# Group-normed outlook attention followed by shifted-window attention over 56x56 feature maps

A Trainium2 kernel in raw Bass, and a series of changes to it. Each change is traced through the code, then its result is given.

The kernel loops over 16 images; each image passes through 7 chunks of outlook attention and then 8 rows of windows with softmax attention. Every engine runs its own program, and counting semaphores, most of whose waits carry the offset `ONE`, order them against each other. In an outlook chunk PE replicates the weights into PSUM banks 5 to 7, and DVE multiplies them with `vpad` into `prod` and `ptail`. Pool sums the first `own[h]` products into `psum_p`, DVE sums the others into `ptail`, Pool adds the two into `y0`, and PE projects `y0` in the next chunk, or after the loop for the last one. In the window part SP spreads the keys from `ks` into `kbd` by DMA, and PE's `scores` wait for these DMAs on `k_in`.

## The inputs

The reference program's inputs, by name, type and shape:

~~~text
x: float32 [16, 56, 56, 192]
L0_conv_W_attn: float32 [192, 54]
L0_conv_b_attn: float32 [54]
L0_conv_W_v: float32 [192, 192]
L0_conv_b_v: float32 [192]
L0_conv_W_proj: float32 [192, 192]
L0_conv_b_proj: float32 [192]
L1_conv_qkv_weight: float32 [576, 192]
L1_conv_qkv_bias: float32 [576]
L1_conv_proj_weight: float32 [192, 192]
L1_conv_proj_bias: float32 [192]
L1_conv_rel_pos_bias_table: float32 [169, 12]
~~~

## The kernel

This version passes the check below. Parts that the changes do not touch are left out, as marked.

~~~python
from contextlib import ExitStack
import numpy as np
import concourse.bass as bass
from concourse import mybir
F32 = mybir.dt.float32
BF16 = mybir.dt.bfloat16
ALU = mybir.AluOpType
ACT = mybir.ActivationFunctionType
AX = mybir.AxisListType
B, H, W, C = 16, 56, 56, 192
HALF = C // 2
EPS = 1e-5
GROUP = C // 32
OHEADS, KK = 6, 9
LOGITS = OHEADS * KK
LP = 66
HK = LOGITS // 2
SPLITS = 3
ROWS = 8
CHUNKS = H // ROWS
CT = ROWS * W
TT = 112
NT = CT // TT
REPS = 2 * KK
PROJECT_SLOTS = (7, 8, 9, 11, 12, 14)
RING = 6
PADD = 6
OWN = (6, 5)
OWN_LAST = (5, 4)
TAILS = 2 * (KK - 1) - sum(OWN)
TAILS_LAST = 2 * (KK - 1) - sum(OWN_LAST)
WS, SHIFT = 7, 3
NH, HD = 12, 16
NW = W // WS
N = WS * WS
RT = NW * N
PAIRS = NW // 2
SLOT = 64
HH = NH // 2
NTAB = 2 * WS - 1
XP = W + SHIFT
ONE = 1
QKV = 8
STEP_TILES = ((0, 1, 2), (3, 4, 5), (6, 7), ())
G1_BANK, G2_BANK = 0, 6
TURN_LAST = 0
BDMA = HH
def mixer(nc, x, wa, ba, wv, bv, wp, bp, wqkv, bqkv, wo, bo, table, sel_in, gmat_in, mask_in, out):
    ctx = ExitStack()
    with ctx:
        def sb(name, shape, dt=F32):
            return ctx.enter_context(nc.sbuf_tensor(name, shape, dt))
        def sem(name):
            return ctx.enter_context(nc.semaphore(name))
# ... lines 55 to 86 left out
        ssh = sb("ssh", [TT, NT * LOGITS])
        sex = sb("sex", [TT, NT * LOGITS])
        ssum = sb("ssum", [TT, NT * OHEADS])
        srec = sb("srec", [TT, NT * OHEADS])
        sa = sb("sa", [TT, NT * LOGITS])
        srest = sb("srest", [TT, NT * LOGITS])
        asp = sb("asp", [TT, NT * 2, SPLITS, HK], BF16)
        at = sb("at", [HK * SPLITS, 2 * 2 * CT], BF16)
        prod = sb("prod", [HALF, RING, CT])
        ptail = sb("ptail", [HALF, 3, CT])
        psum_p = sb("psum_p", [HALF, CT])
        y0 = sb("y0", [HALF, 2, CT])
        xw = sb("xw", [HALF, 2, 2, RT])
        xr = sb("xr", [HALF, 2, 2, RT])
        qs = sb("qs", [HALF, 2, 2, RT + SLOT - N])
        ks = sb("ks", [HALF, 2, RT])
        kbd = sb("kbd", [HALF, 2, 2, HH, RT // 2])
        vs = sb("vs", [2 * N, PAIRS, 2, C])
        vbd = sb("vbd", [2 * N, 2, NW, C])
        ts_ = sb("ts_", [128, 2, NH * N])
        ps_ = sb("ps_", [128, 2, NH * N])
        mx = sb("mx", [128, 2, NH])
        sm = sb("sm", [128, 2, NH])
        rc = sb("rc", [128, 2, NH])
        pt = sb("pt", [2 * N, 2, NH // 2, 2, N])
        yt = sb("yt", [HALF, 2, 2, RT])
        ot = sb("ot", [TT, PAIRS, C])
        P = ctx.enter_context(nc.psum_tensor("P", [128, 8, 512], F32))
        wn = prod[:, :, :].rearrange("p a b -> p (a b)")[:, 0:6 * C].rearrange("p (a b) -> p a b", a=6)
        wno = ptail[:, 0, 0:2 * C].rearrange("p (a b) -> p a b", a=2)
        rel_raw = ts_[:, 0, :].rearrange("p (k h) -> p k h", h=NH)
        mask_s = ps_[:, 0, 0:4 * N].rearrange("p (v k) -> p v k", v=4)
        consts_in = sem("consts_in"); rel_in = sem("rel_in")
        zeroed = sem("zeroed"); rel_zero = sem("rel_zero"); idents = sem("idents"); w_cast = sem("w_cast")
        w_turned = sem("w_turned"); w_kept = sem("w_kept"); bout_mm = sem("bout_mm"); bout_ok = sem("bout_ok")
        rel_ok = sem("rel_ok"); wscaled = sem("wscaled")
        x_in = [sem("x_in0"), sem("x_in1")]
        x_turned = sem("x_turned"); x_kept = sem("x_kept"); x_stat = sem("x_stat")
        g_agg = sem("g_agg"); g_table = sem("g_table"); g_mean = sem("g_mean"); g_dev = sem("g_dev"); g_sq = sem("g_sq")
# ... lines 126 to 148 left out
        def x_load(sp, i, c, slot):
            src = x[bass.ds(i * (H * W) + c * CT, CT), :].rearrange("(t p) n -> p t n", p=TT)
            return sp.dma_start(xin[:, slot, :, :], src)
        NCONST = 20
        def tails(i, G):
            return TAILS * G + (TAILS_LAST - TAILS) * i
        @block.sync
        def _(sp):
# ... lines 157 to 160 left out
            sp.dma_start(wn, wqkv.rearrange("(b p) n -> p b n", p=HALF)).then_inc(consts_in, 16)
            sp.dma_start(wno, wo.rearrange("(b p) n -> p b n", p=HALF)).then_inc(consts_in, 16)
            sp.dma_start(wa_s[:], wa.rearrange("(h p) n -> p h n", p=HALF)).then_inc(consts_in, 16)
            sp.dma_start(wv_s[:], wv.rearrange("(h p) n -> p h n", p=HALF)).then_inc(consts_in, 16)
# ... lines 165 to 175 left out
            for s in range(2):
                for r in range(WS):
# ... lines 178 to 180 left out
                    dst = ts_[p0:p0 + WS, 0, :].rearrange("p (a b) -> p a b", a=WS)
                    sp.dma_start(dst, src).then_inc(rel_in, 16)
            for c in range(CHUNKS):
                if c >= 2:
                    sp.wait_ge(x_turned, ONE + 2 * (c - 1))
                x_load(sp, 0, c, c % 2).then_inc(x_in[c % 2], 16)
            with sp.Fori(0, B) as i:
# ... lines 188 to 191 left out
                def spread_k(w, d):
                    R = NW * i + w
                    made = sp.to_reg(ONE + QKV * R + 2)
                    used = sp.to_reg(ONE + 2 * PAIRS * R
                                     + (0 if isinstance(w, int) and w == 0 else 4 * d + 4 - 2 * PAIRS))
                    sp.wait_ge(qkv_kept, made)
                    sp.wait_ge(sc_mm, used)
                    for m in range(HH):
                        sp.dma_start(kbd[HD * m:HD * m + HD, d, :, m, :],
                                     ks[HD * m:HD * m + HD, :, d * (RT // 2):(d + 1) * (RT // 2)]
                                     ).then_inc(k_in[d], 16)
                def spread_v(w, par):
                    R = NW * i + w
# ... lines 205 to 212 left out
                def store(w, p):
                    R = NW * i + w
# ... lines 215 to 219 left out
                    sp.dma_start(out[bass.ds(i * (H * W) + row * W, n), :], ot[0:n, p, :]
                                 ).then_inc(out_in[p], 16)
                def row_dmas(w, par, first, last, loads):
                    if not last:
                        spread_k(w + 1, 0)
# ... lines 225 to 230 left out
                    if not last:
                        spread_v(w + 1, 1 - par)
                    if not first:
                        store(w - 1, 2)
                    if loads:
                        sp.wait_ge(x_turned, ONE + 2 * (CHUNKS * (i + 1) + w))
                        x_load(sp, after, w + 1, 1 - par).then_inc(x_in[1 - par], 16)
                    if not first:
                        store(w - 1, 3)
                spread_k(0, 0)
                spread_k(0, 1)
                spread_v(0, 0)
                row_dmas(0, 0, True, False, False)
                with sp.Fori(0, NW // 2 - 2) as u:
                    row_dmas(2 * u + 1, 1, False, False, True)
                    row_dmas(2 * u + 2, 0, False, False, True)
                row_dmas(NW - 3, 1, False, False, True)
                row_dmas(NW - 2, 0, False, False, False)
                row_dmas(NW - 1, 1, False, True, False)
                for p in range(PAIRS):
# ... lines 251 to 256 left out
        def _(pe):
# ... lines 258 to 274 left out
            pe.wait_ge(w_cast, 1)
            def stay_warm(n, bank=7):
                for _ in range(n):
                    mm(P[:, bank, :], identb[:], junk[:], start=True, stop=True)
            def group_means(g, bank):
                pe.wait_ge(g_agg, ONE + 3 * (g + 1))
                mm(P[0:HALF, bank, 0:2], gmat[:], mv[:, :, 0], start=True, stop=True).then_inc(g_mean, 1)
            def group_variances(g, bank):
                pe.wait_ge(g_sq, ONE + g + 1)
                mm(P[0:HALF, bank, 2:4], gmat[:], gsq[:], start=True, stop=True).then_inc(g_var, 1)
# ... lines 285 to 301 left out
            def turn_logits(G):
# ... lines 303 to 307 left out
                last.then_inc(l_turned, 1)
            def turn_weights(G):
                pe.wait_ge(sp_low, ONE + G + 1)
                pe.wait_ge(a_kept, ONE + G)
                bank = P[0:HK * SPLITS, 4, :].bitcast(BF16)
                for h in range(2):
                    for t in range(NT):
                        last = turn(bank[:, h * CT + t * TT:h * CT + (t + 1) * TT],
                                    asp[:, 2 * t + h, :, :].rearrange("p s k -> p (s k)"),
                                    identb[0:TT, 0:TT])
                last.then_inc(a_turned, 1)
            def first_logits(G):
                logits(G, 0)
                logits(G, 1)
            def first_values(G):
                values(G, 0, 0)
                values(G, 0, 1)
                turn_logits(G)
            def first_weights(G, between=(None,) * 3):
                for n in range(3):
                    if n < 2:
                        values(G, 1, n)
                    if between[n]:
                        between[n]()
                stay_warm(8)
                turn_weights(G)
                stay_warm(6)
            for c in range(CHUNKS):
                slot = c % 2
                pe.wait_ge(x_in[slot], ONE + 16 * (c // 2 + 1))
                for h in range(2):
                    if c > 0:
                        pe.wait_ge(x_kept, ONE + 2 * (c - 1) + h + 1)
# ... lines 341 to 349 left out
            with pe.Fori(0, B) as i:
                def project(G, c, m, part):
# ... lines 352 to 354 left out
                    else:
                        if m == 0:
                            pe.wait_ge(padd_ok, ONE + 2 * PADD * G + PADD * part)
                        last = mm(P[0:HALF, m, 0:CT], wp_s[:, part - 1, m * HALF:(m + 1) * HALF],
                                  y0[:, part - 1, :], start=False, stop=(part == 2))
                        if part == 2:
                            last.then_inc(o_mm, 1)
                def outlook(c, first, last_chunk):
                    G = CHUNKS * i + c
                    side = []
                    def prepare_next():
                        return [lambda: (logits(G + 1, 0), logits(G + 1, 1)),
                                lambda: (pe.wait_ge(x1_kept, ONE + (2 * G if first else 2 * G - 2)),
                                         values(G + 1, 0, 0)),
                                lambda: turn_logits(G + 1), lambda: values(G + 1, 0, 1),
                                lambda: values(G + 1, 1, 0), lambda: values(G + 1, 1, 1)]
                    if not last_chunk:
                        side += prepare_next()
                    if not first:
                        for m in range(2):
                            for part in range(3):
                                def step(m=m, part=part):
                                    if part == 0:
                                        if not last_chunk:
                                            pe.wait_ge(v_kept, ONE + 2 * (G + 1) + m + 1)
                                    project(G - 1, c - 1, m, part)
                                slot = PROJECT_SLOTS[3 * m + part]
                                side += [None] * (slot - len(side)) + [step]
                    side += [None] * (REPS - len(side))
                    if not last_chunk:
                        side[13] = lambda: turn_weights(G + 1)
                    filler = range(6 if first or last_chunk else 15, REPS)
                    if not first:
                        pe.wait_ge(prod_ok, ONE + REPS * G - 2)
                        stay_warm(5, 5)
                    pe.wait_ge(a_kept, ONE + G + 1)
                    par = (c % 2) * 2 * CT
                    for h in range(2):
                        src = at[:, bass.ds(par + h * CT, CT)]
                        for k in range(KK):
                            n = h * KK + k
                            if n >= 3:
                                pe.wait_ge(prod_ok, ONE + REPS * G + n - 2)
                            elif first:
                                pe.wait_ge(prod_ok, ONE + REPS * G)
                            else:
                                pe.wait_ge(prod_ok, ONE + REPS * G + n - 2)
                            if n in filler:
                                stay_warm(1, 5 + n % 3)
                            mm(P[0:HALF, 5 + n % 3, 0:CT], sel[:, k, :], src, start=True, stop=True
                               ).then_inc(rep_mm, 1)
                            if side[n]:
                                side[n]()
# ... lines 408 to 414 left out
                for part in range(3):
                    if part == 2:
                        pe.wait_ge(prod_ok, ONE + REPS * (G0 + CHUNKS))
                        stay_warm(16)
                    for m in range(2):
                        project(G0 + CHUNKS - 1, CHUNKS - 1, m, part)
                stay_warm(6)
                group_means(2 * i + 1, G2_BANK)
                stay_warm(3)
                group_variances(2 * i + 1, G2_BANK)
                stay_warm(10)
                def qkv(w, par, j):
                    R = NW * i + w
                    if j == 0:
                        pe.wait_ge(xw_ok, ONE + 2 * R + 2)
                    if j >= 2:
                        pe.wait_ge(qkv_kept, ONE + QKV * R + j - 1)
                    elif not (isinstance(w, int) and w == 0):
                        pe.wait_ge(qkv_kept, ONE + QKV * R + j - 1)
                        if not (isinstance(w, int) and w == 1):
                            pe.wait_ge(x_kept, ONE + 2 * (CHUNKS * (i + 1) + w - 3) + j + 1)
                    for h in range(2):
                        if j < 4:
                            col = C * (1 - j // 2) + (j % 2) * HALF
                            last = mm(P[0:HALF, j % 2, 0:RT], wt[:, h, col:col + HALF], xw[:, par, h, :],
                                      start=(h == 0), stop=(h == 1))
                        else:
                            p = j - 4
                            last = mm(P[0:2 * N, j % 2, 0:C], xw[:, par, h, p * 2 * N:(p + 1) * 2 * N],
                                      wt[:, h, 2 * C:3 * C], start=(h == 0), stop=(h == 1))
                    last.then_inc(qkv_mm, 1)
                def scores(w, par, p):
                    R = NW * i + w
                    Q = PAIRS * R + p
                    if p % 2 == 0:
                        pe.wait_ge(k_in[p // 2], ONE + 16 * BDMA * (R + 1))
                    if p == 0:
                        pe.wait_ge(qkv_kept, ONE + QKV * R + 4)
                    for h in range(2):
                        if not (isinstance(w, int) and w == 0 and p == 0):
                            pe.wait_ge(t_add, ONE + 2 * Q + h - 1)
                        for s in range(2):
                            win = 2 * p + s
                            col = (win * N) % (RT // 2)
                            last = mm(P[s * SLOT:(s + 1) * SLOT, 2 + h, 0:HH * N],
                                      qs[:, par, h, win * N:win * N + SLOT],
                                      kbd[:, p // 2, h, :, col:col + N], start=True, stop=True)
                        last.then_inc(sc_mm, 1)
                def turn_probs(w, p):
                    Q = PAIRS * (NW * i + w) + p
# ... lines 465 to 473 left out
                def attend(w, par, p):
                    R = NW * i + w
                    Q = PAIRS * R + p
# ... lines 477 to 488 left out
                def project_out(w, par, p):
                    R = NW * i + w
# ... lines 491 to 502 left out
                def turn_next(w, par, half, last_row):
                    R = NW * i + w
# ... lines 505 to 511 left out
                def window_row(w, par, first, last_row, half=None):
                    for p in range(PAIRS):
                        turn_probs(w, p)
                        if p < 2:
                            scores(w, par, p + 2)
                        elif not last_row:
                            scores(w + 1, 1 - par, p - 2)
                        if not last_row:
                            for j in STEP_TILES[p]:
                                qkv(w + 1, 1 - par, j)
                        if p == (TURN_LAST if last_row else PAIRS - 1) and not first:
                            turn_next(w, par, half, last_row)
                        if last_row and p == 1:
                            pe.wait_ge(x_kept, ONE + 2 * CHUNKS * (i + 2))
                            group_means(2 * i + 2, G1_BANK)
                        if last_row and p == 2:
                            group_variances(2 * i + 2, G1_BANK)
                        if last_row and p == 3:
                            pe.wait_ge(t_add, ONE + 2 * PAIRS * NW * (i + 1))
                            stay_warm(7, 1)
                            first_logits(CHUNKS * (i + 1))
                        elif last_row:
                            if p == 0:
                                pe.wait_ge(x_kept, ONE + 2 * CHUNKS * (i + 2))
                            stay_warm(3, 1)
                        if first and p >= 2:
                            stay_warm(2 if p == 2 else 8)
                        attend(w, par, p)
                        if last_row and p == 3:
                            first_values(CHUNKS * (i + 1))
                        if not first:
                            project_out(w - 1, 1 - par, p)
                for j in range(QKV):
                    qkv(0, 0, j)
                scores(0, 0, 0)
                scores(0, 0, 1)
                stay_warm(20)
                window_row(0, 0, True, False)
                with pe.Fori(0, NW // 2 - 1) as u:
                    window_row(2 * u + 1, 1, False, False, u)
                    window_row(2 * u + 2, 0, False, False, u)
                window_row(NW - 1, 1, False, True, NW // 2 - 1)
                project_out(NW - 1, 1, 0)
                first_weights(CHUNKS * (i + 1), (
                    lambda: project_out(NW - 1, 1, 1),
                    lambda: project_out(NW - 1, 1, 2),
# ... lines 558 to 560 left out
        def _(act):
# ... lines 562 to 569 left out
                else:
                    ins = go(wot[:, :, (b - 6) * HALF:(b - 5) * HALF], src, ACT.Copy)
                ins.then_inc(w_kept, 1)
            def load_table(n, func):
                act.wait_ge(g_table, ONE + n)
                go(table_t[:], eps_s[:], func).then_inc(g_table, 1)
            def deviation(g, bank):
                act.wait_ge(g_var, ONE + g + 1)
                go(gstd[:], P[0:HALF, bank, 2:4], ACT.Sqrt, bias=eps_s[:]).then_inc(g_std, 1)
            act.wait_ge(zeroed, 9)
            act.wait_ge(wscaled, 1)
            act.wait_ge(bout_ok, 1)
            def keep_x(image, c):
                for h in range(2):
                    act.wait_ge(x_turned, ONE + 2 * (CHUNKS * image + c) + h + 1)
                    go(xa[:, h, bass.ds(c * ROWS, ROWS), 0:W],
                       P[0:HALF, h, 0:CT].rearrange("p (r n) -> p r n", n=W), ACT.Copy).then_inc(x_kept, 1)
            def normalize(G, c):
                for h in range(2):
                    if h == 0:
# ... lines 590 to 593 left out
            def keep_logits(G):
                act.wait_ge(l_mm, ONE + G + 1)
                act.wait_ge(l_turned, ONE + G)
                go(lg[0:LOGITS, :], P[0:LOGITS, 2, 0:CT], ACT.Identity, bias=ba_s[:]).then_inc(l_kept, 1)
            def keep_values(G, c, m):
                act.wait_ge(v_mm, ONE + 2 * G + m + 1)
                go(vpad[:, m, bass.ds(c * ROWS + 1, ROWS), 1:W + 1],
                   P[0:HALF, m, 0:CT].rearrange("p (r n) -> p r n", n=W), ACT.Identity,
                   bias=bias[:, 0, m:m + 1]).then_inc(v_kept, 1)
            def exps(G):
                act.wait_ge(s_sub, ONE + G + 1)
                act.wait_ge(s_norm, ONE + G)
                go(sex[:], ssh[:], ACT.Exp).then_inc(s_exp, 1)
            by_half = lambda ap: ap.rearrange("p (n k) -> p n k", k=HK)
            def split_hi(G):
                act.wait_ge(s_norm, ONE + G + 1)
                act.wait_ge(a_turned, ONE + G)
                go(asp[:, :, 0, :], by_half(sa[:]), ACT.Copy).then_inc(sp_hi, 1)
            def split_mid(G):
                act.wait_ge(sp_rest, ONE + G + 1)
                go(asp[:, :, 1, :], by_half(srest[:]), ACT.Copy).then_inc(sp_mid, 1)
            def keep_weights(G, c, clamp):
                act.wait_ge(a_turned, ONE + G + 1)
                act.wait_ge(rep_mm, ONE + (REPS * G if clamp else REPS * (G - 1)))
                go(at[:, bass.ds((c % 2) * 2 * CT, 2 * CT)],
                   P[0:HK * SPLITS, 4, :].bitcast(BF16)[:, 0:2 * CT], ACT.Copy).then_inc(a_kept, 1)
            def first_norm(image, G):
                act.wait_ge(g_ready, ONE + 2 * (2 * image + 1))
                normalize(G, 0)
                load_table(4 * image + 1, ACT.Exp)
            def first_weights(G, between=(None,) * 4):
                exps(G)
                if between[0]:
                    between[0]()
                split_hi(G)
                keep_values(G, 0, 0)
                if between[1]:
                    between[1]()
                split_mid(G)
                keep_values(G, 0, 1)
                for other in between[2:]:
                    if other:
                        other()
                normalize(G + 1, 1)
                keep_weights(G, 0, True)
            for c in range(CHUNKS):
                keep_x(0, c)
            load_table(0, ACT.Sqrt)
            deviation(0, G1_BANK)
            first_norm(0, 0)
            keep_logits(0)
            first_weights(0)
            with act.Fori(0, B) as i:
# ... lines 647 to 652 left out
                def outlook(c, first, last_chunk):
                    G = CHUNKS * i + c
                    if not last_chunk:
                        keep_logits(G + 1)
                        keep_values(G + 1, c + 1, 0)
                        exps(G + 1)
                        keep_values(G + 1, c + 1, 1)
                        split_hi(G + 1)
                        split_mid(G + 1)
                        if not (isinstance(c, int) and c == CHUNKS - 2):
                            normalize(G + 2, c + 2)
                    if not first:
                        keep_x1(G - 1, c - 1)
                    if not last_chunk:
                        keep_weights(G + 1, c + 1, first)
# ... lines 668 to 678 left out
                act.wait_ge(x1_wrap, ONE + 4 * i + 2)
                for h in range(2):
                    go(xa[:, h, H:XP, :], xa[:, h, 0:SHIFT, :], ACT.Copy).then_inc(x1_wrap, 1)
                deviation(2 * i + 1, G2_BANK)
                load_table(4 * i + 3, ACT.Exp)
                def keep_qkv(w, par, j):
                    R = NW * i + w
                    act.wait_ge(qkv_mm, ONE + QKV * R + j + 1)
                    if j == 0:
                        for d in range(2):
                            act.wait_ge(k_in[d], ONE + 16 * BDMA * R)
                    if j == 4:
                        act.wait_ge(v_in, ONE + 64 * R)
                    h = j % 2
                    if j < 2:
                        ins = go(ks[:, h, :], P[0:HALF, h, 0:RT], ACT.Identity, bias=bias[:, 3, h:h + 1])
                    elif j < 4:
                        ins = go(qs[:, par, h, 0:RT], P[0:HALF, h, 0:RT], ACT.Identity, bias=bias[:, 6, h:h + 1])
                    else:
                        dst = vs[:, j - 4, :, :].rearrange("p a (c e d) -> p a c e d", e=2, d=HD)
# ... lines 699 to 702 left out
                def exp_pair(w, p):
                    Q = PAIRS * (NW * i + w) + p
# ... lines 705 to 708 left out
                def keep_probs(w, p):
                    Q = PAIRS * (NW * i + w) + p
# ... lines 711 to 717 left out
                def keep_residual(w, p):
                    R = NW * i + w
                    n = min(TT, RT - TT * p)
                    act.wait_ge(out_mm, ONE + PAIRS * R + p + 1)
                    act.wait_ge(out_in[p], ONE + 16 * R)
                    go(ot[0:n, p, :], P[0:n, 7, C:2 * C], ACT.Copy).then_inc(res_kept, 1)
                def window_row(w, par, first, last_row):
                    for p in range(PAIRS):
                        if p < 3:
                            exp_pair(w, p + 1)
                        elif not last_row:
                            exp_pair(w + 1, 0)
                        keep_probs(w, p)
                        if not last_row:
                            for j in STEP_TILES[p]:
                                keep_qkv(w + 1, 1 - par, j)
                        if p == (TURN_LAST if last_row else PAIRS - 1) and not first:
                            act.wait_ge(xr_ok, ONE + 2 * (NW * i + w + 1))
                            keep_x(i + 1, w - 1)
                        if last_row and p == 2:
                            load_table(4 * i + 4, ACT.Sqrt)
                            deviation(2 * i + 2, G1_BANK)
                        if last_row and p == 3:
                            first_norm(i + 1, CHUNKS * (i + 1))
                            keep_logits(CHUNKS * (i + 1))
                        if not first:
                            keep_residual(w - 1, p)
# ... lines 745 to 755 left out
        def _(dve):
# ... lines 757 to 775 left out
            def deviate(g, bank):
# ... lines 777 to 780 left out
                dve.wait_ge(g_dev, ONE + 3 * g + 2)
                tt(gdev[:], gdev[:], gdev[:], ALU.mult).then_inc(g_dev, 1)
                dve.wait_ge(g_dev, ONE + 3 * g + 3)
                tt(gsq[:], gdev[:], mv[:, :, 1], ALU.add).then_inc(g_sq, 1)
            def coefficients(g):
                dve.wait_ge(g_std, ONE + g + 1)
# ... lines 787 to 806 left out
            def soft_sum(G):
                dve.wait_ge(s_exp, ONE + G + 1)
                red(ssum[:], by_head(sex[:]), AX.X, ALU.add).then_inc(s_sum, 1)
                dve.wait_ge(s_sum, ONE + G + 1)
                dve.wait_ge(s_norm, ONE + G)
                nc.vector.reciprocal(srec[:], ssum[:]).then_inc(s_rec, 1)
# ... lines 813 to 819 left out
            with dve.Fori(0, B) as i:
                def stat_x1(G, c):
                    for m in range(2):
                        dve.wait_ge(x1_kept, ONE + 2 * G + m + 1)
                        nc.vector.bn_stats(stats[:, m, bass.ds(c, 1), :].rearrange("p a s -> p (a s)"),
                                           xa[:, m, bass.ds(c * ROWS, ROWS), 0:W]).then_inc(x1_stat, 1)
                def outlook(c, first, last_chunk):
                    G = CHUNKS * i + c
                    own = OWN_LAST if last_chunk else OWN
                    dve.wait_ge(v_kept, ONE + 2 * (G + 1))
                    for h in range(2):
                        for k in range(KK):
                            n = h * KK + k
                            di, dj = k // 3, k % 3
                            dve.wait_ge(rep_mm, ONE + REPS * G + n + 1)
                            if k < RING:
                                dst = prod[:, k, :]
                                if h == 0 and first:
                                    dve.wait_ge(padd_ok, ONE + 2 * PADD * G)
                                else:
                                    before = min(max(k, 1), (OWN[1] if h == 0 else own[0]) - 1)
                                    dve.wait_ge(padd_ok, ONE + 2 * PADD * G + PADD * (h - 1) + before)
                            else:
                                dst = ptail[:, k - RING, :]
                                if k == RING:
                                    dve.wait_ge(padd_ok, ONE + 2 * PADD * G + PADD * h)
                            if di == 2 and dj == 0 and not last_chunk:
                                dve.wait_ge(v_kept, ONE + 2 * (G + 1) + h + 1)
                            tt(dst.rearrange("p (r n) -> p r n", n=W),
                               P[0:HALF, 5 + n % 3, 0:CT].rearrange("p (r n) -> p r n", n=W),
                               vpad[:, h, bass.ds(c * ROWS + di, ROWS), dj:dj + W], ALU.mult).then_inc(prod_ok, 1)
                            if not last_chunk and n == 3:
                                soft_shift(G + 1)
                            if not last_chunk and n == 6:
                                soft_sum(G + 1)
                        dve.wait_ge(prod_ok, ONE + REPS * G + h * KK + KK)
                        rest = [prod[:, k, :] for k in range(own[h], RING)] + [ptail[:, 1, :], ptail[:, 2, :]]
                        for n, term in enumerate(rest):
                            if n > 0:
                                dve.wait_ge(tail_ok, ONE + tails(i, G) + h * (KK - 1 - own[0]) + n)
                            tt(ptail[:, 0, :], ptail[:, 0, :], term, ALU.add).then_inc(tail_ok, 1)
                    if not first:
                        stat_x1(G - 1, c - 1)
                G0 = CHUNKS * i
                outlook(0, True, False)
                with dve.Fori(1, CHUNKS - 1) as c:
                    outlook(c, False, False)
                outlook(CHUNKS - 1, False, True)
                stat_x1(G0 + CHUNKS - 1, CHUNKS - 1)
                aggregate(2 * i + 1, x1_stat, 2 * CHUNKS * (i + 1))
# ... lines 870 to 873 left out
                def stage_norm(w, par, h):
                    R = NW * i + w
                    dve.wait_ge(qkv_mm, ONE + (QKV * NW * i if isinstance(w, int) and w < 2 else QKV * (R - 1)))
                    rows = xa[:, h, bass.ds(WS * w + SHIFT, WS), SHIFT:XP].rearrange("p r (j c) -> p j r c", c=WS)
                    ts(xw[:, par, h, :].rearrange("p (j r c) -> p j r c", r=WS, c=WS), rows,
                       ga[:, h:h + 1], gb[:, h:h + 1], ALU.mult, ALU.add).then_inc(xw_ok, 1)
                def stage_residual(w, par, h):
                    R = NW * i + w
                    dve.wait_ge(out_mm, ONE + (PAIRS * NW * i if isinstance(w, int) and w < 2 else PAIRS * (R - 1)))
                    ts(xr[:, par, h, :].rearrange("p (r n) -> p r n", n=W),
                       xa[:, h, bass.ds(WS * w + SHIFT, WS), 0:W], bout[:, h:h + 1], None,
                       ALU.add).then_inc(xr_ok, 1)
                def score_max(w, p, bottom):
                    Q = PAIRS * (NW * i + w) + p
# ... lines 888 to 890 left out
                    for h in range(2):
                        dve.wait_ge(sc_mm, ONE + 2 * Q + h + 1)
                        cols = slice(h * HH * N, (h + 1) * HH * N)
                        tt(ts_[:, p % 2, cols], P[:, 2 + h, 0:HH * N], relb[:, kind, cols], ALU.add).then_inc(t_add, 1)
                    dve.wait_ge(t_add, ONE + 2 * Q + 2)
                    red(mx[:, p % 2, :], ts_[:, p % 2, :].rearrange("p (h k) -> p h k", h=NH), AX.X,
                        ALU.max).then_inc(t_max, 1)
                def prob_sum(w, p):
                    Q = PAIRS * (NW * i + w) + p
# ... lines 900 to 902 left out
                    red(sm[:, p % 2, :], ps_[:, p % 2, :].rearrange("p (h k) -> p h k", h=NH), AX.X,
                        ALU.add).then_inc(p_sum, 1)
                    dve.wait_ge(p_sum, ONE + Q + 1)
                    nc.vector.reciprocal(rc[:, p % 2, :], sm[:, p % 2, :]).then_inc(p_rec, 1)
                def keep_y(w, par, p):
                    R = NW * i + w
                    Q = PAIRS * R + p
                    dve.wait_ge(y_mm, ONE + Q + 1)
                    if p == 0:
                        dve.wait_ge(out_mm, ONE + (PAIRS * NW * i if isinstance(w, int) and w < 2 else PAIRS * (R - 1)))
                    for h in range(2):
                        src = P[0:HALF, 6, h * 2 * N:(h + 1) * 2 * N].rearrange("p (s r c) -> p s r c", s=2, c=WS)
# ... lines 915 to 924 left out
                def finish(w, p):
                    R = NW * i + w
# ... lines 927 to 929 left out
                def window_row(w, par, first, last_row):
                    bottom = last_row
                    if last_row:
                        stage_residual(w, par, 0)
                        stage_residual(w, par, 1)
                    for p in range(PAIRS):
                        if p < 3:
                            prob_sum(w, p + 1)
                        elif not last_row:
                            prob_sum(w + 1, 0)
                        if p < 2:
                            score_max(w, p + 2, bottom)
                        elif not last_row:
                            score_max(w + 1, p - 2, w == NW - 2 if isinstance(w, int) else False)
                        if last_row and p == 1:
                            deviate(2 * i + 2, G1_BANK)
                        keep_y(w, par, p)
                        if last_row and p == 2:
                            coefficients(2 * i + 2)
                        if last_row and p == 3:
                            soft_shift(CHUNKS * (i + 1))
                        if not first:
                            finish(w - 1, p)
                        if last_row:
                            if p == TURN_LAST:
                                stat_x(i + 1, w - 1)
                                aggregate(2 * i + 2, x_stat, 2 * CHUNKS * (i + 2))
                        elif p == 0 and not (isinstance(w, int) and w == NW - 2):
                            for h in range(2):
                                stage_norm(w + 2, par, h)
                        elif 1 <= p < 3:
                            stage_residual(w, par, p - 1)
                        elif p == 3 and not first:
                            stat_x(i + 1, w - 1)
# ... lines 964 to 980 left out
        def _(pool):
# ... lines 982 to 987 left out
            for s in counted:
                pool.sem_inc(s, ONE)
            pool.memset(kbd[:], 0.0).then_inc(zeroed, 1)
            pool.memset(vbd[:], 0.0).then_inc(zeroed, 1)
            pool.memset(lg[:], 0.0).then_inc(zeroed, 1)
            pool.memset(vs[:], 0.0).then_inc(zeroed, 1)
            pool.memset(vpad[:, 0, :, :], 0.0).then_inc(zeroed, 1)
            pool.memset(vpad[:, 1, :, :], 0.0).then_inc(zeroed, 1)
            pool.memset(qs[:, 0, :, :], 0.0).then_inc(zeroed, 1)
            pool.memset(qs[:, 1, :, :], 0.0).then_inc(zeroed, 1)
            pool.memset(junk[:], 0.0).then_inc(idents, 1)
            pool.memset(eps_s[:], EPS).then_inc(zeroed, 1)
            tt = nc.gpsimd.tensor_tensor
            by_head = lambda ap: ap.rearrange("p (n k) -> p n k", k=KK)
            by_half = lambda ap: ap.rearrange("p (n k) -> p n k", k=HK)
            def soft_split(G, step):
# ... lines 1004 to 1008 left out
                elif step == 1:
                    pool.wait_ge(sp_hi, ONE + G + 1)
                    tt(by_half(srest[:]), by_half(sa[:]), asp[:, :, 0, :], ALU.subtract).then_inc(sp_rest, 1)
                else:
                    pool.wait_ge(sp_mid, ONE + G + 1)
                    tt(asp[:, :, 2, :], by_half(srest[:]), asp[:, :, 1, :], ALU.subtract).then_inc(sp_low, 1)
            for step in range(3):
                soft_split(0, step)
            with pool.Fori(0, B) as i:
                def outlook(c, last_chunk):
                    G = CHUNKS * i + c
                    own = OWN_LAST if last_chunk else OWN
                    for h in range(2):
                        A = 2 * PADD * G + PADD * h
                        D = REPS * G + KK * h
                        pool.wait_ge(padd_ok, ONE + A)
                        pool.wait_ge(prod_ok, ONE + D + 2)
                        tt(psum_p[:], prod[:, 0, :], prod[:, 1, :], ALU.add).then_inc(padd_ok, 1)
                        for k in range(2, own[h]):
                            pool.wait_ge(prod_ok, ONE + D + k + 1)
                            pool.wait_ge(padd_ok, ONE + A + k - 1)
                            tt(psum_p[:], psum_p[:], prod[:, k, :], ALU.add
                               ).then_inc(padd_ok, 1 if k < own[h] - 1 else PADD - k)
                            if h == 0 and k >= RING - 3 and not last_chunk:
                                soft_split(G + 1, k - (RING - 3))
                        pool.wait_ge(tail_ok, ONE + tails(i, G) + (KK - 1 - own[0] if h == 0 else 2 * (KK - 1) - sum(own)))
                        pool.wait_ge(padd_ok, ONE + A + PADD - 1)
                        pool.wait_ge(o_mm, ONE + 2 * G)
                        tt(y0[:, h, :], psum_p[:], ptail[:, 0, :], ALU.add).then_inc(padd_ok, 1)
                G0 = CHUNKS * i
                outlook(0, False)
                with pool.Fori(1, CHUNKS - 1) as c:
                    outlook(c, False)
                outlook(CHUNKS - 1, True)
                per_head = lambda ap: ap.rearrange("p (h k) -> p h k", h=NH)
                spread = lambda ap: ap.unsqueeze(2).to_broadcast([128, NH, N])
                def shift_pair(w, p):
                    Q = PAIRS * (NW * i + w) + p
# ... lines 1047 to 1049 left out
                def normalize_pair(w, p):
                    Q = PAIRS * (NW * i + w) + p
# ... lines 1052 to 1054 left out
                def window_row(w, last_row):
                    for p in range(PAIRS):
                        if p < 3:
                            normalize_pair(w, p + 1)
                        elif not last_row:
                            normalize_pair(w + 1, 0)
                        if p < 2:
                            shift_pair(w, p + 2)
                        elif not last_row:
                            shift_pair(w + 1, p - 2)
# ... lines 1065 to 1072 left out
_INS = ["x", "L0_conv_W_attn", "L0_conv_b_attn", "L0_conv_W_v", "L0_conv_b_v", "L0_conv_W_proj",
# ... lines 1074 to 1095 left out
def kernel(**inputs):
# ... lines 1097 to 1100 left out
    for name in _INS:
# ... lines 1102 to 1105 left out
        args.append(nc.dram_tensor(f"in_{name}", a.shape, mybir.dt.from_np(a.dtype), kind="ExternalInput").ap())
    for name, a in _constants().items():
        arrays[f"in_{name}"] = a
        args.append(nc.dram_tensor(f"in_{name}", a.shape, mybir.dt.from_np(a.dtype), kind="ExternalInput").ap())
    args.append(nc.dram_tensor("out", (B * H * W, C), F32, kind="ExternalOutput").ap())
# ... lines 1111 to 1114 left out
~~~

## The check

Each version is built for the chip and then run in the instruction-level simulator with its race detector on. The run must end, and the outputs must be finite and agree with the reference within bounds. A version can fail by a data race (a PSUM bank conflict among them), a semaphore race, a deadlock, NaN or inf, wrong values, a read of memory that it has not written, or a refusal by the build. The simulator fills memory that was never written with NaN and refuses most reads of bytes that still belong to an earlier tile.

## Change 1, to the kernel above

~~~diff
--- before.py
+++ after.py
@@ -22,10 +22,10 @@
 TT = 112
 NT = CT // TT
 REPS = 2 * KK
-PROJECT_SLOTS = (7, 8, 9, 11, 12, 14)
+PROJECT_SLOTS = (6, 7, 8, 10, 11, 12)
 RING = 6
 PADD = 6
-OWN = (6, 5)
+OWN = (5, 6)
 OWN_LAST = (5, 4)
 TAILS = 2 * (KK - 1) - sum(OWN)
 TAILS_LAST = 2 * (KK - 1) - sum(OWN_LAST)
@@ -41,7 +41,7 @@
 XP = W + SHIFT
 ONE = 1
 QKV = 8
-STEP_TILES = ((0, 1, 2), (3, 4, 5), (6, 7), ())
+STEP_TILES = ((0, 1), (2, 3, 4), (5, 6, 7), ())
 G1_BANK, G2_BANK = 0, 6
 TURN_LAST = 0
 BDMA = HH
@@ -93,7 +93,7 @@
         asp = sb("asp", [TT, NT * 2, SPLITS, HK], BF16)
         at = sb("at", [HK * SPLITS, 2 * 2 * CT], BF16)
         prod = sb("prod", [HALF, RING, CT])
-        ptail = sb("ptail", [HALF, 3, CT])
+        ptail = sb("ptail", [HALF, 2, 3, CT])
         psum_p = sb("psum_p", [HALF, CT])
         y0 = sb("y0", [HALF, 2, CT])
         xw = sb("xw", [HALF, 2, 2, RT])
@@ -113,7 +113,7 @@
         ot = sb("ot", [TT, PAIRS, C])
         P = ctx.enter_context(nc.psum_tensor("P", [128, 8, 512], F32))
         wn = prod[:, :, :].rearrange("p a b -> p (a b)")[:, 0:6 * C].rearrange("p (a b) -> p a b", a=6)
-        wno = ptail[:, 0, 0:2 * C].rearrange("p (a b) -> p a b", a=2)
+        wno = ptail[:, 0, 0, 0:2 * C].rearrange("p (a b) -> p a b", a=2)
         rel_raw = ts_[:, 0, :].rearrange("p (k h) -> p k h", h=NH)
         mask_s = ps_[:, 0, 0:4 * N].rearrange("p (v k) -> p v k", v=4)
         consts_in = sem("consts_in"); rel_in = sem("rel_in")
@@ -382,8 +382,8 @@
                                 side += [None] * (slot - len(side)) + [step]
                     side += [None] * (REPS - len(side))
                     if not last_chunk:
-                        side[13] = lambda: turn_weights(G + 1)
-                    filler = range(6 if first or last_chunk else 15, REPS)
+                        side[14] = lambda: turn_weights(G + 1)
+                    filler = range(6 if first or last_chunk else 12, REPS)
                     if not first:
                         pe.wait_ge(prod_ok, ONE + REPS * G - 2)
                         stay_warm(5, 5)
@@ -840,9 +840,9 @@
                                     before = min(max(k, 1), (OWN[1] if h == 0 else own[0]) - 1)
                                     dve.wait_ge(padd_ok, ONE + 2 * PADD * G + PADD * (h - 1) + before)
                             else:
-                                dst = ptail[:, k - RING, :]
-                                if k == RING:
-                                    dve.wait_ge(padd_ok, ONE + 2 * PADD * G + PADD * h)
+                                dst = ptail[:, h, k - RING, :]
+                                if k == RING and not (first and h == 1):
+                                    dve.wait_ge(padd_ok, ONE + 2 * PADD * G - PADD * (0 if first else 1 - h))
                             if di == 2 and dj == 0 and not last_chunk:
                                 dve.wait_ge(v_kept, ONE + 2 * (G + 1) + h + 1)
                             tt(dst.rearrange("p (r n) -> p r n", n=W),
@@ -853,11 +853,11 @@
                             if not last_chunk and n == 6:
                                 soft_sum(G + 1)
                         dve.wait_ge(prod_ok, ONE + REPS * G + h * KK + KK)
-                        rest = [prod[:, k, :] for k in range(own[h], RING)] + [ptail[:, 1, :], ptail[:, 2, :]]
+                        rest = [prod[:, k, :] for k in range(own[h], RING)] + [ptail[:, h, 1, :], ptail[:, h, 2, :]]
                         for n, term in enumerate(rest):
                             if n > 0:
                                 dve.wait_ge(tail_ok, ONE + tails(i, G) + h * (KK - 1 - own[0]) + n)
-                            tt(ptail[:, 0, :], ptail[:, 0, :], term, ALU.add).then_inc(tail_ok, 1)
+                            tt(ptail[:, h, 0, :], ptail[:, h, 0, :], term, ALU.add).then_inc(tail_ok, 1)
                     if not first:
                         stat_x1(G - 1, c - 1)
                 G0 = CHUNKS * i
@@ -1034,7 +1034,7 @@
                         pool.wait_ge(tail_ok, ONE + tails(i, G) + (KK - 1 - own[0] if h == 0 else 2 * (KK - 1) - sum(own)))
                         pool.wait_ge(padd_ok, ONE + A + PADD - 1)
                         pool.wait_ge(o_mm, ONE + 2 * G)
-                        tt(y0[:, h, :], psum_p[:], ptail[:, 0, :], ALU.add).then_inc(padd_ok, 1)
+                        tt(y0[:, h, :], psum_p[:], ptail[:, h, 0, :], ALU.add).then_inc(padd_ok, 1)
                 G0 = CHUNKS * i
                 outlook(0, False)
                 with pool.Fori(1, CHUNKS - 1) as c:
~~~

The change gives each half its own `ptail`, sets `OWN` to `(5, 6)`, and moves `PROJECT_SLOTS`, `STEP_TILES`, `turn_weights` and the filler range. Two things are to be checked: whether each `ptail` half is rewritten only after Pool's `y0` add has read it, and whether Pool's `range(2, own[h])` loop issues every `soft_split` step, so that `sp_low` reaches the count `turn_weights` awaits.

Each half of a chunk adds `PADD` = 6 to `padd_ok`: with `own` 5 the sums give 1 + 1 + 1 + 2, with 6 they give five ones, and the `y0` add gives the sixth. At `k == RING` DVE waits for `12 * G - 6` above `ONE` in half 0 and `12 * G` in half 1, the counts that chunk G-1's `y0` adds of those halves leave. In a first chunk half 0's wait covers both. The `ptail` halves are safe.

Pool calls `soft_split(G + 1, k - (RING - 3))` inside `for k in range(2, own[h])`, for `h == 0` and `k >= 3`, in all but the last chunk. With `own[0]` = 5, `k` ends at 4: steps 0 and 1 are issued, and step 2, which increments `sp_low`, is not.

In chunk 0, `sp_low` holds, above `ONE`, only the increment of `soft_split(0, step)`. `side[14]` calls `turn_weights(1)`, which needs two. PE stops after 15 replicating matmuls, DVE waits on `rep_mm` for the sixteenth, and half 1's tail adds stay unissued. Pool waits at half 1's `y0` for five tail adds and has three. Any later `soft_split` stands behind that wait, so the circle is closed.

Verdict: it deadlocks.

Result: the version deadlocked.

~~~text
DeadlockException: Deadlock detected!
simulate(): machine quiescent with 5 timeline(s) still parked — deadlock:
  Core 0: PL waits for DVE, DVE waits for PE, PE waits for PL.
  The program has branches, so an instruction said to be still to come may never run.
  Core 0: PL is stuck at I-5803 (RegisterAlu, just before kernel.py:1037): tail_ok (Sem146) is 4 and must be >= 6. DVE I-3948 (TensorTensor, kernel.py:860) adds 1 on each pass of its loop, and DVE is stuck in that loop at I-4005; 16 more instructions would add to it.
  Core 0: DVE is stuck at I-4005 (RegisterAlu, just before kernel.py:848): rep_mm (Sem144) is 16 and must be >= 17. PE I-908 (Matmult, kernel.py:404) adds 1 on each pass of its loop, and PE is stuck in that loop at I-996; 53 more instructions would add to it.
[cut]
~~~

## Change 2, to the kernel above

~~~diff
--- before.py
+++ after.py
@@ -22,10 +22,10 @@
 TT = 112
 NT = CT // TT
 REPS = 2 * KK
-PROJECT_SLOTS = (7, 8, 9, 11, 12, 14)
+PROJECT_SLOTS = (6, 7, 8, 9, 10, 11)
 RING = 6
 PADD = 6
-OWN = (6, 5)
+OWN = (6, 6)
 OWN_LAST = (5, 4)
 TAILS = 2 * (KK - 1) - sum(OWN)
 TAILS_LAST = 2 * (KK - 1) - sum(OWN_LAST)
@@ -41,7 +41,7 @@
 XP = W + SHIFT
 ONE = 1
 QKV = 8
-STEP_TILES = ((0, 1, 2), (3, 4, 5), (6, 7), ())
+STEP_TILES = ((0, 1), (2, 3, 4), (5, 6, 7), ())
 G1_BANK, G2_BANK = 0, 6
 TURN_LAST = 0
 BDMA = HH
@@ -93,7 +93,7 @@
         asp = sb("asp", [TT, NT * 2, SPLITS, HK], BF16)
         at = sb("at", [HK * SPLITS, 2 * 2 * CT], BF16)
         prod = sb("prod", [HALF, RING, CT])
-        ptail = sb("ptail", [HALF, 3, CT])
+        ptail = sb("ptail", [HALF, 2, 3, CT])
         psum_p = sb("psum_p", [HALF, CT])
         y0 = sb("y0", [HALF, 2, CT])
         xw = sb("xw", [HALF, 2, 2, RT])
@@ -113,7 +113,7 @@
         ot = sb("ot", [TT, PAIRS, C])
         P = ctx.enter_context(nc.psum_tensor("P", [128, 8, 512], F32))
         wn = prod[:, :, :].rearrange("p a b -> p (a b)")[:, 0:6 * C].rearrange("p (a b) -> p a b", a=6)
-        wno = ptail[:, 0, 0:2 * C].rearrange("p (a b) -> p a b", a=2)
+        wno = ptail[:, 0, 0, 0:2 * C].rearrange("p (a b) -> p a b", a=2)
         rel_raw = ts_[:, 0, :].rearrange("p (k h) -> p k h", h=NH)
         mask_s = ps_[:, 0, 0:4 * N].rearrange("p (v k) -> p v k", v=4)
         consts_in = sem("consts_in"); rel_in = sem("rel_in")
@@ -383,7 +383,7 @@
                     side += [None] * (REPS - len(side))
                     if not last_chunk:
                         side[13] = lambda: turn_weights(G + 1)
-                    filler = range(6 if first or last_chunk else 15, REPS)
+                    filler = range(6 if first or last_chunk else 12, REPS)
                     if not first:
                         pe.wait_ge(prod_ok, ONE + REPS * G - 2)
                         stay_warm(5, 5)
@@ -840,9 +840,9 @@
                                     before = min(max(k, 1), (OWN[1] if h == 0 else own[0]) - 1)
                                     dve.wait_ge(padd_ok, ONE + 2 * PADD * G + PADD * (h - 1) + before)
                             else:
-                                dst = ptail[:, k - RING, :]
-                                if k == RING:
-                                    dve.wait_ge(padd_ok, ONE + 2 * PADD * G + PADD * h)
+                                dst = ptail[:, h, k - RING, :]
+                                if k == RING and not (first and h == 1):
+                                    dve.wait_ge(padd_ok, ONE + 2 * PADD * G - PADD * (0 if first else 1 - h))
                             if di == 2 and dj == 0 and not last_chunk:
                                 dve.wait_ge(v_kept, ONE + 2 * (G + 1) + h + 1)
                             tt(dst.rearrange("p (r n) -> p r n", n=W),
@@ -853,11 +853,11 @@
                             if not last_chunk and n == 6:
                                 soft_sum(G + 1)
                         dve.wait_ge(prod_ok, ONE + REPS * G + h * KK + KK)
-                        rest = [prod[:, k, :] for k in range(own[h], RING)] + [ptail[:, 1, :], ptail[:, 2, :]]
+                        rest = [prod[:, k, :] for k in range(own[h], RING)] + [ptail[:, h, 1, :], ptail[:, h, 2, :]]
                         for n, term in enumerate(rest):
                             if n > 0:
                                 dve.wait_ge(tail_ok, ONE + tails(i, G) + h * (KK - 1 - own[0]) + n)
-                            tt(ptail[:, 0, :], ptail[:, 0, :], term, ALU.add).then_inc(tail_ok, 1)
+                            tt(ptail[:, h, 0, :], ptail[:, h, 0, :], term, ALU.add).then_inc(tail_ok, 1)
                     if not first:
                         stat_x1(G - 1, c - 1)
                 G0 = CHUNKS * i
@@ -1034,7 +1034,7 @@
                         pool.wait_ge(tail_ok, ONE + tails(i, G) + (KK - 1 - own[0] if h == 0 else 2 * (KK - 1) - sum(own)))
                         pool.wait_ge(padd_ok, ONE + A + PADD - 1)
                         pool.wait_ge(o_mm, ONE + 2 * G)
-                        tt(y0[:, h, :], psum_p[:], ptail[:, 0, :], ALU.add).then_inc(padd_ok, 1)
+                        tt(y0[:, h, :], psum_p[:], ptail[:, h, 0, :], ALU.add).then_inc(padd_ok, 1)
                 G0 = CHUNKS * i
                 outlook(0, False)
                 with pool.Fori(1, CHUNKS - 1) as c:
~~~

The change gives each half its own `ptail`, sets `OWN` to `(6, 6)`, and moves `PROJECT_SLOTS`, `STEP_TILES` and the filler range. Two things are to be checked: whether the `padd_ok` wait at `k == RING` holds DVE until Pool's `y0` add has read that `ptail` half, and whether DVE rewrites `prod[:, 5, :]` only after Pool has added it into `psum_p`.

Each half adds 6 to `padd_ok`: five by the sums into `psum_p` and one by the `y0` add that reads `ptail[:, h, 0, :]`. After chunk G-1's half 0 the count above `ONE` is `12 * G - 6`, after its half 1 it is `12 * G`. DVE's wait at `k == RING` asks for exactly these in halves 0 and 1, and in a first chunk half 0 asks for `12 * G`, which covers both. Pool's `y0` add also waits for the tail adds, two per half with `TAILS` = 4 and three and four in the last chunk, so all of that half is free.

For `k` = 5 in half 0 of any chunk but the first, whose half 0 waits for `12 * G`, `before` is `min(5, OWN[1] - 1)` = 5, so DVE waits for `12 * G - 1`, the count after Pool's fifth sum of the previous half 1, which reads `prod[:, 5, :]`. Half 1 waits for `12 * G + 5`, the same sum of half 0. In the last chunk `own[0]` is 5; there DVE's own first tail add reads slot 5, and its `tail_ok` wait precedes half 1.

`own[0]` = 6 still reaches `k` = 5, so Pool issues all three `soft_split` steps. The moved `PROJECT_SLOTS` stand behind the six entries of `prepare_next` and ahead of `side[13]`, and `STEP_TILES` still issues tiles 0 to 3 before the next row's `scores` at `p` = 2.

Verdict: it passes the check.

Result: the version passed the check.

## Change 3, to the kernel above

~~~diff
--- before.py
+++ after.py
@@ -237,8 +237,6 @@
                         x_load(sp, after, w + 1, 1 - par).then_inc(x_in[1 - par], 16)
                     if not first:
                         store(w - 1, 3)
-                spread_k(0, 0)
-                spread_k(0, 1)
                 spread_v(0, 0)
                 row_dmas(0, 0, True, False, False)
                 with sp.Fori(0, NW // 2 - 2) as u:
@@ -325,10 +323,10 @@
                 turn_logits(G)
             def first_weights(G, between=(None,) * 3):
                 for n in range(3):
+                    if between[n]:
+                        between[n]()
                     if n < 2:
                         values(G, 1, n)
-                    if between[n]:
-                        between[n]()
                 stay_warm(8)
                 turn_weights(G)
                 stay_warm(6)
@@ -422,7 +420,7 @@
                 group_means(2 * i + 1, G2_BANK)
                 stay_warm(3)
                 group_variances(2 * i + 1, G2_BANK)
-                stay_warm(10)
+                stay_warm(12)
                 def qkv(w, par, j):
                     R = NW * i + w
                     if j == 0:
~~~

The change removes the two `spread_k` calls for row 0, runs `between[n]` before `values` in PE's `first_weights`, and lengthens one `stay_warm` to 12. Two things are to be checked: whether the waits of PE and ACT in the new `first_weights` order can all be met without a cycle, and whether `kbd` is filled and `k_in` reaches its awaited count before `scores` of row 0.

PE's `first_weights` with `project_out` entries is called after `window_row(NW - 1, 1, False, True, NW // 2 - 1)`. Its default `between` is `(None,) * 3`, under which the order of `values` stays as it was. Row 0 of image 0 comes earlier in PE's program than that call, so the `k_in` wait is reached first.

`scores(0, 0, 0)` waits on `k_in[0]` for `ONE + 16 * BDMA * (R + 1)`, 96 above `ONE` at `R` = 0. The increments come from the six DMAs of a `spread_k(..., 0)`, 16 each. The calls for row 0 are gone; `row_dmas(0, 0, True, False, False)` begins with `spread_k(1, 0)`, which first waits for ten increments of `qkv_kept`.

Row 0 gives eight. The other two are `keep_qkv(1, 1, j)` for `j` = 0 and 1 on ACT, which wait on `qkv_mm` for tiles of row 1. PE issues those in `window_row(0, 0, True, False)`, behind the blocked `scores`. DVE's `score_max` likewise waits on `sc_mm` from those scores, so row 0's softmax, whose first two `exp_pair` calls stand ahead of those `keep_qkv` calls on ACT, cannot begin. PE waits for SP, SP for ACT, and ACT, by way of the softmax, for PE.

Verdict: it deadlocks.

Result: the version deadlocked.

~~~text
DeadlockException: Deadlock detected!
simulate(): machine quiescent with 7 timeline(s) still parked — deadlock:
  Core 0: ACT waits for PL, PL waits for DVE, DVE waits for PE, PE waits for SP, SP waits for ACT.
  The program has branches, so an instruction said to be still to come may never run.
  Core 0: ACT is stuck at I-6233 (FusedRegOps, just before kernel.py:706): t_sub (Sem162) is 1 and must be >= 2. PL I-5990 (TensorTensor, kernel.py:1046) would add 1, but PL is stuck at it; 7 more instructions would add to it.
  Core 0: PL is stuck at I-5990 (TensorTensor, kernel.py:1046): t_max (Sem161) is 1 and must be >= 2. DVE I-4573 (TensorReduce, kernel.py:894) would add 1, but comes 3 instructions after I-4567, where DVE is stuck; 23 more instructions would add to it.
[cut]
~~~
